# Routing step: granularity of the one-hot slot table handed from the Vector engine to the Tensor engine, and the length of the clock-keeping run before it

A Trainium2 kernel in raw Bass, reviewed for correctness before it was run.

## The reference

~~~python
import numpy as np
import jax
import jax.numpy as jnp
def _softmax(x, axis=-1):
    return jax.nn.softmax(x, axis=axis)
def _gelu(x):
    return jax.nn.gelu(x, approximate=True)
def _silu(x):
    return jax.nn.silu(x)
def _sigmoid(x):
    return jax.nn.sigmoid(x)
def _layernorm(x, axis=-1, eps=1e-05):
    m = jnp.mean(x, axis=axis, keepdims=True)
    v = jnp.var(x, axis=axis, keepdims=True)
    return (x - m) / jnp.sqrt(v + eps)
def _scatter_add(tgt, idx, src, axis=0):
    return tgt.at[idx].add(src)
def _segment_sum(src, seg, n):
    return jax.ops.segment_sum(src, seg, n)
kernel_name = 'mk_hybrid_d1_jaxref_r8_8c681b'
def setup_inputs(seed: int=0):
    np.random.seed(seed)
    _w = jnp.asarray
    def _L0_attn_a_setup():
        import jax, jax.numpy as jnp
        import numpy as np
        HEADS = 4
        DIM_HEAD = 32
        EPS = 1e-05
        key = jax.random.key(seed)
        ks = jax.random.split(key, 6)
        b, n, dim = (8, 512, 128)
        hidden = HEADS * DIM_HEAD
        x = jax.random.normal(ks[0], (b, n, dim), dtype=jnp.float32)
        gamma = jnp.ones((1, 1, dim), dtype=jnp.float32)
        beta = jnp.zeros((1, 1, dim), dtype=jnp.float32)
        w_qkv = jax.random.normal(ks[1], (dim, hidden * 3), dtype=jnp.float32) / np.sqrt(dim)
        w_out = jax.random.normal(ks[2], (hidden, dim), dtype=jnp.float32) / np.sqrt(hidden)
        b_out = jnp.zeros((dim,), dtype=jnp.float32)
        return {'x': x, 'gamma': gamma, 'beta': beta, 'w_qkv': w_qkv, 'w_out': w_out, 'b_out': b_out}
    _L0_attn_a_in = _L0_attn_a_setup()
    def _L0_attn_b_setup():
        import jax, jax.numpy as jnp
        import numpy as np
        D_MODEL = 128
        IDX_HEADS = 4
        IDX_DIM = 64
        TOP_K = 32
        def _rope(x):
            B, S, D = x.shape
            half = D // 2
            inv_freq = 1.0 / 10000.0 ** (jnp.arange(half, dtype=jnp.float32) / half)
            ang = jnp.arange(S, dtype=jnp.float32)[:, None] * inv_freq[None, :]
            cos, sin = (jnp.cos(ang), jnp.sin(ang))
            x1, x2 = (x[..., :half], x[..., half:])
            return jnp.concatenate([x1 * cos - x2 * sin, x1 * sin + x2 * cos], axis=-1)
        key = jax.random.key(seed)
        ks = jax.random.split(key, 11)
        B, S, D = (2, 512, D_MODEL)
        s = 0.02
        return {'x': jax.random.normal(ks[0], (B, S, D), dtype=jnp.float32), 'w_qkv': jax.random.normal(ks[1], (3 * D, D), dtype=jnp.float32) * s, 'b_qkv': jnp.zeros((3 * D,), dtype=jnp.float32), 'w_o': jax.random.normal(ks[2], (D, D), dtype=jnp.float32) * s, 'b_o': jnp.zeros((D,), dtype=jnp.float32), 'w_iq': jax.random.normal(ks[3], (IDX_HEADS * IDX_DIM, D), dtype=jnp.float32) * s, 'b_iq': jnp.zeros((IDX_HEADS * IDX_DIM,), dtype=jnp.float32), 'w_ik': jax.random.normal(ks[4], (IDX_DIM, D), dtype=jnp.float32) * s, 'b_ik': jnp.zeros((IDX_DIM,), dtype=jnp.float32), 'w_iw': jax.random.normal(ks[5], (IDX_HEADS, D), dtype=jnp.float32) * s, 'b_iw': jnp.zeros((IDX_HEADS,), dtype=jnp.float32)}
    _L0_attn_b_in = _L0_attn_b_setup()
    def _L0_ffn_setup():
        import jax, jax.numpy as jnp
        import numpy as np
        H, E, DFF = (128, 8, 512)
        key = jax.random.key(seed)
        ks = jax.random.split(key, 7)
        s = lambda *shape: 1.0 / np.sqrt(shape[-2] if len(shape) > 1 else shape[-1])
        x = jax.random.normal(ks[0], (2, 256, H), dtype=jnp.float32)
        Wr = jax.random.normal(ks[1], (H, E), dtype=jnp.float32) * (1.0 / np.sqrt(H))
        br = jnp.zeros((E,), dtype=jnp.float32)
        W1 = jax.random.normal(ks[2], (E, H, DFF), dtype=jnp.float32) * (1.0 / np.sqrt(H))
        b1 = jnp.zeros((E, DFF), dtype=jnp.float32)
        W2 = jax.random.normal(ks[3], (E, DFF, H), dtype=jnp.float32) * (1.0 / np.sqrt(DFF))
        b2 = jnp.zeros((E, H), dtype=jnp.float32)
        return {'x': x, 'Wr': Wr, 'br': br, 'W1': W1, 'b1': b1, 'W2': W2, 'b2': b2}
    _L0_ffn_in = _L0_ffn_setup()
    _d = {'L0_attn_a_x': _L0_attn_a_in['x'], 'L0_attn_a_gamma': _L0_attn_a_in['gamma'], 'L0_attn_a_beta': _L0_attn_a_in['beta'], 'L0_attn_a_w_qkv': _L0_attn_a_in['w_qkv'], 'L0_attn_a_w_out': _L0_attn_a_in['w_out'], 'L0_attn_a_b_out': _L0_attn_a_in['b_out'], 'L0_attn_b_w_qkv': _L0_attn_b_in['w_qkv'], 'L0_attn_b_b_qkv': _L0_attn_b_in['b_qkv'], 'L0_attn_b_w_o': _L0_attn_b_in['w_o'], 'L0_attn_b_b_o': _L0_attn_b_in['b_o'], 'L0_attn_b_w_iq': _L0_attn_b_in['w_iq'], 'L0_attn_b_b_iq': _L0_attn_b_in['b_iq'], 'L0_attn_b_w_ik': _L0_attn_b_in['w_ik'], 'L0_attn_b_b_ik': _L0_attn_b_in['b_ik'], 'L0_attn_b_w_iw': _L0_attn_b_in['w_iw'], 'L0_attn_b_b_iw': _L0_attn_b_in['b_iw'], 'L0_ffn_Wr': _L0_ffn_in['Wr'], 'L0_ffn_br': _L0_ffn_in['br'], 'L0_ffn_W1': _L0_ffn_in['W1'], 'L0_ffn_b1': _L0_ffn_in['b1'], 'L0_ffn_W2': _L0_ffn_in['W2'], 'L0_ffn_b2': _L0_ffn_in['b2']}
    _x0 = _d['L0_attn_a_x']
    _d['L0_attn_a_x'] = jax.random.normal(jax.random.fold_in(jax.random.key(seed), 1), (16, 256, 128), dtype=_x0.dtype)
    del _x0
    return _d
def reference(L0_attn_a_x, L0_attn_a_gamma, L0_attn_a_beta, L0_attn_a_w_qkv, L0_attn_a_w_out, L0_attn_a_b_out, L0_attn_b_w_qkv, L0_attn_b_b_qkv, L0_attn_b_w_o, L0_attn_b_b_o, L0_attn_b_w_iq, L0_attn_b_b_iq, L0_attn_b_w_ik, L0_attn_b_b_ik, L0_attn_b_w_iw, L0_attn_b_b_iw, L0_ffn_Wr, L0_ffn_br, L0_ffn_W1, L0_ffn_b1, L0_ffn_W2, L0_ffn_b2):
    def _L0_attn_a_ref(x, gamma, beta, w_qkv, w_out, b_out):
        import jax, jax.numpy as jnp
        import numpy as np
        HEADS = 4
        DIM_HEAD = 32
        EPS = 1e-05
        b, n, dim = x.shape
        mean = jnp.mean(x, axis=2, keepdims=True)
        var = jnp.var(x, axis=2, keepdims=True)
        xn = (x - mean) / jnp.sqrt(var + EPS) * gamma + beta
        qkv = jnp.einsum('bnc,ck->bnk', xn, w_qkv)
        q, k, v = jnp.split(qkv, 3, axis=2)
        def to_heads(t):
            return t.reshape(b, n, HEADS, DIM_HEAD)
        q, k, v = (to_heads(q), to_heads(k), to_heads(v))
        q = q * DIM_HEAD ** (-0.5)
        k = jax.nn.softmax(k, axis=1)
        context = jnp.einsum('bnhd,bnhe->bhde', k, v)
        out = jnp.einsum('bhde,bnhd->bnhe', context, q)
        out = out.reshape(b, n, HEADS * DIM_HEAD)
        out = jnp.einsum('bnk,kc->bnc', out, w_out) + b_out
        return out + x
    def _L0_attn_b_ref(x, w_qkv, b_qkv, w_o, b_o, w_iq, b_iq, w_ik, b_ik, w_iw, b_iw):
        import jax, jax.numpy as jnp
        import numpy as np
        D_MODEL = 128
        IDX_HEADS = 4
        IDX_DIM = 64
        TOP_K = 32
        def _rope(x):
            B, S, D = x.shape
            half = D // 2
            inv_freq = 1.0 / 10000.0 ** (jnp.arange(half, dtype=jnp.float32) / half)
            ang = jnp.arange(S, dtype=jnp.float32)[:, None] * inv_freq[None, :]
            cos, sin = (jnp.cos(ang), jnp.sin(ang))
            x1, x2 = (x[..., :half], x[..., half:])
            return jnp.concatenate([x1 * cos - x2 * sin, x1 * sin + x2 * cos], axis=-1)
        B, S, D = x.shape
        qkv = x @ w_qkv.T + b_qkv
        Q, K, V = jnp.split(qkv, 3, axis=-1)
        Q, K = (_rope(Q), _rope(K))
        iq = (x @ w_iq.T + b_iq).reshape(B, S, IDX_HEADS, IDX_DIM)
        ik = x @ w_ik.T + b_ik
        iw = x @ w_iw.T + b_iw
        head_scores = jax.nn.relu(jnp.einsum('bqhd,bkd->bhqk', iq, ik))
        index_scores = jnp.einsum('bhqk,bqh->bqk', head_scores, iw)
        k = min(TOP_K, S)
        _, top_idx = jax.lax.top_k(index_scores, k)
        mask = jnp.zeros((B, S, S), dtype=bool)
        mask = mask.at[jnp.arange(B)[:, None, None], jnp.arange(S)[None, :, None], top_idx].set(True)
        attn_bias = jnp.where(mask, 0.0, -jnp.inf)
        scale = 1.0 / np.sqrt(D).astype(np.float32)
        logits = jnp.einsum('bqd,bkd->bqk', Q, K) * scale + attn_bias
        attn = jax.nn.softmax(logits, axis=-1)
        attn_out = jnp.einsum('bqk,bkd->bqd', attn, V)
        return attn_out @ w_o.T + b_o
    def _L0_ffn_ref(x, Wr, br, W1, b1, W2, b2):
        import jax, jax.numpy as jnp
        import numpy as np
        H, E, DFF = (128, 8, 512)
        B, S, Hd = x.shape
        n_exp = W1.shape[0]
        xt = x.reshape(-1, Hd)
        logits = xt @ Wr + br
        probs = jax.nn.softmax(logits, axis=-1)
        gate = jnp.max(probs, axis=-1)
        idx = jnp.argmax(probs, axis=-1)
        h1 = jnp.maximum(jnp.einsum('th,ehf->etf', xt, W1) + b1[:, None, :], 0.0)
        ye = jnp.einsum('etf,efh->eth', h1, W2) + b2[:, None, :]
        onehot = jax.nn.one_hot(idx, n_exp, dtype=xt.dtype)
        y = jnp.einsum('te,eth->th', onehot, ye) * gate[:, None]
        return y.reshape(B, S, Hd)
    x = L0_attn_a_x
    x = x + _L0_attn_a_ref(_layernorm(x, axis=-1), L0_attn_a_gamma, L0_attn_a_beta, L0_attn_a_w_qkv, L0_attn_a_w_out, L0_attn_a_b_out)
    x = x + _L0_ffn_ref(_layernorm(x, axis=-1), L0_ffn_Wr, L0_ffn_br, L0_ffn_W1, L0_ffn_b1, L0_ffn_W2, L0_ffn_b2)
    x = x + _L0_attn_b_ref(_layernorm(x, axis=-1), L0_attn_b_w_qkv, L0_attn_b_b_qkv, L0_attn_b_w_o, L0_attn_b_b_o, L0_attn_b_w_iq, L0_attn_b_b_iq, L0_attn_b_w_ik, L0_attn_b_b_ik, L0_attn_b_w_iw, L0_attn_b_b_iw)
    x = x + _L0_ffn_ref(_layernorm(x, axis=-1), L0_ffn_Wr, L0_ffn_br, L0_ffn_W1, L0_ffn_b1, L0_ffn_W2, L0_ffn_b2)
    return x
_drawn_inputs = setup_inputs
def setup_inputs(seed=0):
    import zlib
    import numpy as np
    out = dict(_drawn_inputs(seed))
    spreads = {'L0_attn_a_gamma': (1.0, 0.2),
     'L0_attn_a_beta': (0.0, 0.1),
     'L0_attn_a_b_out': (0.0, 0.1),
     'L0_attn_b_b_qkv': (0.0, 0.541),
     'L0_attn_b_b_o': (0.0, 0.1),
     'L0_attn_b_b_iq': (0.0, 0.8),
     'L0_attn_b_b_ik': (0.0, 0.8),
     'L0_attn_b_b_iw': (0.0, 0.8),
     'L0_ffn_br': (0.0, 0.1),
     'L0_ffn_b1': (0.0, 0.284),
     'L0_ffn_b2': (0.0, 0.1)}
    factors = {'L0_attn_b_w_qkv': 6.513,
     'L0_attn_b_w_o': 3.758,
     'L0_attn_b_w_iq': 5.925,
     'L0_attn_b_w_ik': 6.482,
     'L0_attn_b_w_iw': 6.57}
    for name, (base, spread) in spreads.items():
        noise = np.random.default_rng([zlib.crc32(name.encode()), seed]).standard_normal(out[name].shape)
        drawn = base * np.exp(spread * noise) if base else spread * noise
        out[name] = jnp.asarray(drawn.astype(out[name].dtype))
    for name, factor in factors.items():
        out[name] = (out[name] * factor).astype(out[name].dtype)
    return out
~~~

## The kernel before

This version passed the check below.

Parts that the change does not touch are left out, as marked.

~~~python
from contextlib import ExitStack
import numpy as np
import concourse.bass as bass
from concourse import mybir
F32 = mybir.dt.float32
BF16 = mybir.dt.bfloat16
I32 = mybir.dt.int32
U32 = mybir.dt.uint32
ALU = mybir.AluOpType
ACT = mybir.ActivationFunctionType
AX = mybir.AxisListType
P = 128
B, S, D = 16, 256, 128
C = S // P
T = B * C
TOKENS = B * S
HEADS, DIM_HEAD = 4, 32
IDX_HEADS, IDX_DIM, TOP_K = 4, 64, 32
E, F = 8, 512
FC = F // P
NT = T + E - 1
RAISED = {0: (1,), 1: (2, 3), 2: (4,), 3: (5,), 4: (6,), 5: (7,)}
SHIFTED = {0: (0,), 1: (1,), 2: (2, 3), 3: (4,), 4: (5,), 5: (6,), 6: (7,)}
TURN, HEAD = 8, 8
LIST, EXPERTS = 32, 20
TE_LEN = 48
EARLY = 24
EPS = 1e-5
ROW = 2 * D + 1
NEG = -3.0e38
KEEP_SLOTS, KEEP_ROUTE, KEEP_RANK, KEEP_GATHER, KEEP_STATS, KEEP_START = 22, 28, 8, 44, 14, 12
AHEAD, SLOW = (3, 8), 12
MAGIC = 1.5 * 2.0**30
W1_AT, B1_AT, B2_AT, W2_AT = 0, F, F + FC, F + FC + D
W1_LEN, W_LEN = W2_AT, W2_AT + F
CONSTS = [("ident", P), ("blocks", P), ("ones", P), ("below", P), ("cos", S), ("sin", S), ("jth", TE_LEN),
          ("down", E), ("keep", E * T), ("step", E), ("part", 1)]
FIRST = 3 * P
CONST_AT, CONST_LEN = {}, 0
for _name, _len in CONSTS:
    CONST_AT[_name] = (CONST_LEN, CONST_LEN + _len)
    CONST_LEN += _len
def constant_table():
    half = D // 2
    inv = (1.0 / 10000.0 ** (np.arange(half, dtype=np.float32) / np.float32(half))).astype(np.float32)
    ang = (np.arange(S, dtype=np.float32)[:, None] * inv[None, :]).astype(np.float32)
    cos, sin = np.cos(ang).T, np.sin(ang).T
    rows = np.arange(P)
    t = {
        "ident": np.eye(P),
        "blocks": rows[:, None] // DIM_HEAD == rows[None, :] // DIM_HEAD,
        "below": np.where(rows[:, None] < rows[None, :], 0.0, -1.0),
        "ones": np.ones((P, P)),
        "cos": np.concatenate([cos, cos]),
        "sin": np.concatenate([-sin, sin]),
        "jth": np.broadcast_to(np.arange(TE_LEN) * P, (P, TE_LEN)),
        "down": np.broadcast_to(E - np.arange(E), (P, E)),
        "keep": np.broadcast_to(np.arange(E * T) % T != 0, (P, E * T)),
        "step": np.broadcast_to(np.arange(E) * P, (P, E)),
        "part": rows[:, None],
    }
    return np.concatenate([np.asarray(t[n], np.float32).reshape(P, -1) for n, _ in CONSTS], axis=1)
class Step:
    def __init__(self, base, unroll=1, turn=0):
        self.base, self.unroll, self.turn = base, unroll, turn
    def item(self, lag):
        return self.base - lag + self.unroll * self.turn
    def slot(self, lag, ring):
        return (self.base - lag) % ring
    def lap(self, lag, ring):
        return (self.base - lag) // ring + self.unroll // ring * self.turn
    def on(self, lag, items):
        return not isinstance(self.turn, int) or 0 <= self.base - lag < items
def steps(eng, items, lag, head, unroll, ahead=0):
    turns = (items - ahead - head) // unroll
    for s in range(head):
        yield Step(s)
    with eng.Fori(0, turns) as turn:
        for k in range(unroll):
            yield Step(head + k, unroll, turn)
    for s in range(head + turns * unroll, items + lag):
        yield Step(s)
def after(eng, sem, count):
    if not isinstance(count, int) or count > 0:
        eng.wait_ge(sem, count)
def alone(eng, sem, count, passed):
    if isinstance(count, int):
        after(eng, sem, count)
    else:
        eng.wait_ge(sem, count)
        eng.sem_inc(passed, 1)
def build(nc, x, w_attn, w_idx, w_experts, b1_cols, b2, w_router, cols, b_out, b_o, b_iw, b_r, consts, out):
    with ExitStack() as ctx:
        def sb(name, shape, dt=F32):
            return ctx.enter_context(nc.sbuf_tensor(name, shape, dt))
        def sem(name):
            return ctx.enter_context(nc.semaphore(name))
        def sems(name, n):
            return [sem(f"{name}{i}") for i in range(n)]
        bank = [ctx.enter_context(nc.psum_tensor(f"bank{i}", [P, 512], F32)) for i in range(8)]
        rows_dram = [nc.dram_tensor(f"rows{i}", [TOKENS, ROW], F32, kind="Internal").ap() for i in range(2)]
        x2_dram = nc.dram_tensor("x2", [TOKENS, D], F32, kind="Internal").ap()
        X = sb("X", [P, T, D])
        cst = sb("cst", [P, CONST_LEN])
        WE = sb("WE", [P, E, W_LEN])
        WA = sb("WA", [P, 4 * D])
        WR = sb("WR", [P, E])
        COL = sb("COL", [P, 10])
        WB = sb("WB", [P, 10 * D])
        WVO = sb("WVO", [P, D])
        bout_bc = sb("bout_bc", [P, D])
# ... lines 112 to 158 left out
        pb = sb("pb", [P, E])
        slot_tab = sb("slot_tab", [P, P, T], BF16)
        tile_tab = sb("tile_tab", [P, T, T], BF16)
        col128 = sb("col128", [P, T], BF16)
        tile_of = sb("tile_of", [P, T], BF16)
        place = sb("place", [P, T], BF16)
        oneh_slot = sb("oneh_slot", [P, P, T], BF16)
        is_tile = sb("is_tile", [P, T, T], BF16)
        oneh_tile = sb("oneh_tile", [P, 2, T, T], BF16)
# ... lines 168 to 179 left out
        G_RING = 4
# ... lines 181 to 222 left out
        for n in "ab":
            tails.append({k: sem(f"{n}t_{k}") for k in
                          ("x", "st", "xf", "T", "xfT", "R", "lg") + (("mv", "ve", "rs") if n == "a" else ())} | {
                          "store": sems(f"{n}t_store", 2), "rest": sem(f"{n}t_rest")})
        rt = {k: sem(f"r_{k}") for k in ("v", "sub", "exp", "exp0", "gate", "rank", "tot", "tab", "tiles", "part", "col", "slots",
                                        "inv", "idx", "te", "mask")}
        ffns = [{k: sem(f"f{n}_{k}") for k in
# ... lines 230 to 252 left out
        def _(sp):
# ... lines 254 to 279 left out
            def store_gates(n):
                for k, (lo, hi) in enumerate(((0, EARLY), (EARLY, T))):
                    sp.wait_ge(rt["gate"], 2 * n + k + 1)
                    sp.dma_start(rows_dram[n][lo * P:hi * P, 2 * D:ROW].rearrange("(c p) d -> p c d", p=P),
                                 gate[:, lo:hi].unsqueeze(2), allow_slow_non_contiguous=True).then_inc(tails[n]["rest"], 16)
            for st in steps(sp, B, 0, 4, 2):
                store_rows(0, st, 0, lambda b, r: X[:, tiles(b), :])
# ... lines 287 to 298 left out
        def _(pool):
# ... lines 300 to 302 left out
            pool.memset(mhalf[:, :, :], -0.5).then_inc(c_half, 1)
            pool.iota(slot_tab[:, :, :], [[-1, P], [0, T]], base=-1, channel_multiplier=0,
                      allow_small_or_imprecise_dtypes=True).then_inc(rt["tab"], 1)
            pool.iota(tile_tab[:, :, :], [[1, T], [0, T]], base=0, channel_multiplier=0,
# ... lines 307 to 311 left out
            def deviations(g, lo=0, hi=per):
                cs = slice(g * per + lo, g * per + hi)
                pool.wait_ge(a_var, g + 1)
                pool.tensor_tensor(r1[:, :, cs], v1[:, :, cs], mhalf[:, :, lo:hi], ALU.pow).then_inc(a_pow, 1)
            deviations(0, 0, C)
            deviations(0, C)
# ... lines 318 to 324 left out
            for st in steps(pool, B, 3, 7, 4, ahead=1):
                for g in RAISED.get(st.base, ()):
                    deviations(g)
                if st.on(1, B):
# ... lines 329 to 331 left out
                    pool.tensor_tensor(xres[r][:, :, :], xres[r][:, :, :],
                                       bout_bc[:, :].unsqueeze(1).to_broadcast([P, C, D]), ALU.add).then_inc(a_xres, 1)
                if st.on(3, B):
                    rstd(tails[0], vpe3, mv3, rs3, st.item(3), st.slot(3, 2))
# ... lines 336 to 387 left out
            for s in range(B + 2):
                b, r = s, s % 2
                if b < B:
                    after(pool, tails[1]["xf"], b - 2)
                    pool.wait_ge(b_["pje"], 8 * b + 7)
                    pool.tensor_tensor(qk[r][:, 0:2, :], qk[r][:, 0:2, :], const("cos").unsqueeze(1).to_broadcast([P, 2, S]),
                                       ALU.mult).then_inc(b_["rp"], 1)
                    pool.tensor_tensor(qk[r][:, 2:4, :], qk[r][:, 2:4, :], const("sin").unsqueeze(1).to_broadcast([P, 2, S]),
                                       ALU.mult).then_inc(b_["rp"], 1)
                    add_heads(b, r, 0)
# ... lines 398 to 404 left out
                if b < B:
                    after(pool, tails[1]["xf"], b - 1)
                    pool.wait_ge(b_["xb"], b + 1)
                    pool.tensor_tensor(X[:, b * C:(b + 1) * C, :], X[:, b * C:(b + 1) * C, :],
                                       bo_bc[:, :].unsqueeze(1).to_broadcast([P, C, D]), ALU.add).then_inc(b_["xo"], 1)
            experts_pool(1)
        @block.tensor
        def _(pe):
# ... lines 413 to 427 left out
                for c in range(C):
                    mm = pe.transpose(where[:, c * P:(c + 1) * P], xf[r][:, c, :], ident)
                mm.then_inc(t["T"], 1)
            pe.wait_ge(ld_c, 48)
            keep_clock(KEEP_START, bank[7][:, 0:P])
            for st in steps(pe, B, 6, 7, 4, ahead=1):
                b, r = st.item(0), st.slot(0, 2)
                if st.on(0, B):
                    pe.wait_ge(a_xa, b + 1)
                    after(pe, a_xaT, b)
                    for c in range(C):
                        mm = pe.transpose(bank[2][:, c * P:(c + 1) * P], xa[r][:, c, :], ident)
                    mm.then_inc(a_T, 1)
                if st.on(1, B):
                    p, q = st.item(1), st.slot(1, 2)
                    pe.wait_ge(a_exp, p + 1)
                    after(pe, a_ek, p)
                    for c in range(C):
                        mm = pe.transpose(bank[5][:, c * P:(c + 1) * P], ekT[q][:, c * P:(c + 1) * P], ident)
                    mm.then_inc(a_ekT, 1)
                if st.on(2, B):
                    p, q = st.item(2), st.slot(2, 2)
                    pe.wait_ge(a_cm, p + 1)
                    pe.matmul(bank[3][:, D:2 * D], cm[q][:, :], WA[:, 3 * D:4 * D], start=True, stop=True).then_inc(a_G, 1)
                if st.base == 6:
                    pe.wait_ge(ld_w, 64)
                if st.base >= B + 2:
                    if st.on(5, B):
                        keep_clock(3, bank[1][:, 0:P])
                        turn_xf(0, st.item(5), st.slot(5, 2), late(st.item(5)), 1)
                if st.on(6, B):
                    router(0, st.item(6), st.slot(6, 2), late(st.item(6))[:, S:S + C * E],
                           int(st.base >= B + 4))
                if st.on(0, B):
                    k = st.slot(0, 4)
                    pe.wait_ge(a_xaT, b + 1)
                    after(pe, a_exp, b)
                    pe.matmul(bank[0][:, 0:S], WA[:, D:2 * D], xaT[k][:, :], start=True, stop=True).then_inc(a_K, 1)
                    after(pe, a_va, b)
                    for c in range(C):
                        mm = pe.matmul(bank[1][:, c * D:(c + 1) * D], xaT[k][:, c * P:(c + 1) * P],
                                       WA[:, 2 * D:3 * D], start=True, stop=True)
                    mm.then_inc(a_V, 1)
                if st.on(2, B):
                    p, q = st.item(2), st.slot(2, 2)
                    pe.wait_ge(a_Gs, p + 1)
                    after(pe, a_Hs, p)
                    pe.matmul(bank[7][:, 0:D], WA[:, 0:D], Gs[q][:, :], start=True, stop=True).then_inc(a_H, 1)
                if st.on(5, B) and st.base < B + 2:
                    turn_xf(0, st.item(5), st.slot(5, 2), bank[6])
                if st.on(1, B):
                    p, q = st.item(1), st.slot(1, 2)
                    pe.wait_ge(a_ek, p + 1)
                    pe.wait_ge(a_va, p + 1)
                    after(pe, a_Gs, p)
                    for c in range(C):
                        mm = pe.matmul(bank[3][:, 0:D], va[q][:, c, :], ek[q][:, c, :], start=(c == 0), stop=(c == C - 1))
                    mm.then_inc(a_ctx, 1)
                if st.on(2, B):
                    p, q = st.item(2), st.slot(2, 2)
                    pe.wait_ge(a_Hs, p + 1)
                    after(pe, tails[0]["x"], p)
                    for c in range(C):
                        mm = pe.matmul(bank[4][:, c * D:(c + 1) * D], xaT[st.slot(2, 4)][:, c * P:(c + 1) * P], Hs[q][:, :],
                                       start=True, stop=True)
                    mm.then_inc(a_out, 1)
            def route_tensor(n):
                keep_clock(KEEP_RANK, bank[1][:, 0:P])
                pe.wait_ge(rt["rank"], n + 1)
                pe.matmul(bank[0][:, 0:E], const("below"), incl[:, :, T - 1], start=True, stop=True)
                pe.matmul(bank[0][:, E:2 * E], ones, incl[:, :, T - 1], start=True, stop=True).then_inc(rt["tot"], 1)
                if n == 0:
                    pe.wait_ge(ld_wb, 48)
                    pe.wait_ge(b_["row"], 1)
                    pe.matmul(bank[3][:, 0:D], bv_rep[:, :], WB[:, 7 * D:8 * D], start=True, stop=True)
                    pe.matmul(bank[4][:, 0:D], WB[:, 8 * D:9 * D], WB[:, 7 * D:8 * D], start=True, stop=True).then_inc(b_["wvo"], 1)
                keep_clock(KEEP_SLOTS, bank[2][:, 0:P])
                pe.wait_ge(rt["part"], n + 1)
                pe.wait_ge(rt["col"], n + 1)
                for c in range(T):
                    if c % (T // 2) == 0:
                        pe.wait_ge(rt["slots"], 2 * n + c // (T // 2) + 1)
                    mm = pe.matmul(bank[1][:, 0:2 * T].rearrange("p (a j) -> p a j", a=2), oneh_slot[:, :, c],
                                   oneh_tile[:, :, :, c], start=(c == 0), stop=(c == T - 1))
                mm.then_inc(rt["inv"], 1)
                keep_clock(KEEP_ROUTE, bank[2][:, 0:P])
            def experts_tensor(n):
                f = ffns[n]
                pe.wait_ge(rt["te"], n + 1)
                for s in range(NT + 2):
                    st = Step(s)
                    if s == 0:
                        tile = loaded(mybir.EngineType.PE, ti, 0, LIST, T - 1)
                        expert = loaded(mybir.EngineType.PE, te, 0, EXPERTS, E - 1)
                    if s - 1 == LIST:
                        tile = loaded(mybir.EngineType.PE, ti, LIST, NT - LIST, T - 1)
                    if s - 2 == EXPERTS:
                        expert = loaded(mybir.EngineType.PE, te, EXPERTS, NT - EXPERTS, E - 1)
                    if st.on(0, T):
                        j, r = st.item(0), st.slot(0, 2)
                        g = st.slot(0, G_RING)
                        pe.wait_ge(f["g"][g], 16 * (st.lap(0, G_RING) + 1))
                        after(pe, f["xgT"], j - 1)
                        pe.transpose(bank[6 + r][:, 0:P], xg[:, j, 0:D], ident).then_inc(f["T"], 1)
                    if st.on(1, NT):
                        j, r = st.item(1), st.slot(1, 2)
                        pe.wait_ge(f["xgT"], min(j + 1, T))
                        pe.wait_ge(f["w1"], j + 1)
                        after(pe, f["hA"], 2 * (j - 1))
                        after(pe, f["hV"], 2 * (j - 1))
                        moving = xgT[:, bass.ds(tile[(s - 1) % LIST], 1), :].rearrange("p a d -> p (a d)")
                        for k in range(FC):
                            mm = pe.matmul(bank[r + 2 * (k // 2)][:, k % 2 * P:(k % 2 + 1) * P],
                                           w1[st.slot(1, 4)][:, k * P:(k + 1) * P], moving, start=True, stop=True)
                            if k % 2:
                                mm.then_inc(f["H"], 1)
                    if st.on(2, NT):
                        j, r = st.item(2), st.slot(2, 2)
                        pe.wait_ge(f["hA"], 2 * (j + 1))
                        pe.wait_ge(f["hV"], 2 * (j + 1))
                        after(pe, f["yb"], j - 1)
                        for k in range(FC):
                            mm = pe.matmul(bank[4 + r][:, 0:D], hT[r][:, k, :],
                                           WE[:, bass.ds(expert[(s - 2) % EXPERTS], 1), W2_AT + k * D:W2_AT + (k + 1) * D
                                              ].rearrange("p a d -> p (a d)"), start=(k == 0), stop=(k == FC - 1))
                        mm.then_inc(f["Y"], 1)
            route_tensor(0)
            experts_tensor(0)
            pe.wait_ge(ffns[0]["y"], NT)
            pe.wait_ge(b_["vo"], 2)
            keep_clock(KEEP_GATHER, bank[4][:, 0:P])
            pe.wait_ge(b_["x"][0], 16 * C)
            keep_clock(KEEP_STATS, bank[4][:, 0:P])
            def turn_rows(b, r):
                pe.wait_ge(b_["xb"], b + 1)
                for c in range(C):
                    mm = pe.transpose(bank[4][:, c * P:(c + 1) * P], xb[r][:, c, :], ident)
                mm.then_inc(b_["T"], 1)
            turn_rows(0, 0)
            for st in (Step(s) for s in range(B + 4)):
                def project(pair):
                    b, r = st.item(0), st.slot(0, 2)
                    after(pe, b_["pje"], 8 * b + 2 * (pair - 1))
                    for i in (2 * pair, 2 * pair + 1):
                        to = bank[2 + pair % 2][:, i % 2 * S:(i % 2 + 1) * S]
                        if i < 7:
                            mm = pe.matmul(to, WB[:, i * D:(i + 1) * D], xbT[r][:, :], start=True, stop=True)
                        else:
                            for c in range(C):
                                mm = pe.matmul(to[:, c * D:(c + 1) * D], xbT[r][:, c * P:(c + 1) * P], WVO[:, :],
                                               start=True, stop=True)
                    mm.then_inc(b_["pj"], 1)
                def turn_probabilities(b, r, c):
                    pe.wait_ge(b_["exp"], C * b + c + 1)
                    for k in range(C):
                        mm = pe.transpose(bank[4][:, c * S + k * P:c * S + (k + 1) * P], pr[r][:, c, k * P:(k + 1) * P], ident)
                    return mm
                def index_scores(c):
                    b, r = st.item(0), st.slot(0, 2)
                    for h in range(IDX_HEADS):
                        lo = IDX_DIM * (h % 2)
                        if h < 2:
# ... lines 590 to 843 left out
        def _(dve):
# ... lines 845 to 867 left out
            def coefficients(g):
                cs = slice(g * per, (g + 1) * per)
                dve.wait_ge(a_pow, g + 2)
                dve.tensor_scalar(xs[:, 0, cs], r1[:, 0, cs], 1.0, None, ALU.add)
                dve.scalar_tensor_tensor(xs[:, 1, cs], mv1[:, cs, 0], -1.0, r1[:, 0, cs], ALU.mult, ALU.mult).then_inc(a_coef, 1)
            def variances(g):
                cs = slice(g * per, (g + 1) * per)
                dve.wait_ge(ld_x[g // 2], 16)
                for c in range(g * per, (g + 1) * per):
# ... lines 877 to 882 left out
                dve.wait_ge(a_stat, 2 * g + 2)
                dve.tensor_scalar(v1[:, 0, cs], mv1[:, cs, 1], EPS, None, ALU.add)
                dve.tensor_scalar(v1[:, 1, cs], mv1[:, cs, 1], 1.0 + EPS, EPS * EPS, ALU.mult, ALU.add).then_inc(a_var, 1)
            def twice_normal(b, r):
                after(dve, a_T, b - 1)
# ... lines 888 to 898 left out
            def route_differences(n, k):
                lo, hi = ((0, EARLY), (EARLY, T))[k]
                every = lambda a: a[:, lo:hi].unsqueeze(2).to_broadcast([P, hi - lo, E])
                dve.wait_ge(tails[n]["lg"], hi // C)
                link(dve.tensor_tensor(r_a[:, lo:hi, :], logits[:, lo:hi, :],
                                       br_bc[:, :].unsqueeze(1).to_broadcast([P, hi - lo, E]), ALU.add))
                link(dve.tensor_reduce(v(0)[:, lo:hi], r_a[:, lo:hi, :], AX.X, ALU.max))
                dve.tensor_tensor(r_a[:, lo:hi, :], r_a[:, lo:hi, :], every(v(0)), ALU.subtract).then_inc(rt["sub"], 1)
            def route_choices(n, k):
                lo, hi = ((0, EARLY), (EARLY, T))[k]
                every = lambda a: a[:, lo:hi].unsqueeze(2).to_broadcast([P, hi - lo, E])
                dve.wait_ge(rt["exp"], 2 * n + k + 1)
                link(dve.scalar_tensor_tensor(r_c[:, lo:hi, :], r_b[:, lo:hi, :], exp0[:, :],
                                              const("down").unsqueeze(1).to_broadcast([P, hi - lo, E]), ALU.is_equal, ALU.mult))
                link(dve.tensor_reduce(v(1)[:, lo:hi], r_c[:, lo:hi, :], AX.X, ALU.max))
                link(dve.tensor_tensor(oh[:, :, lo:hi].rearrange("p e t -> p t e"), r_c[:, lo:hi, :], every(v(1)), ALU.is_equal))
# ... lines 915 to 923 left out
            for st in steps(dve, B, 4, 7, 4, ahead=1):
                b, r = st.item(0), st.slot(0, 2)
                if st.base == 0:
                    variances(1)
                for g in SHIFTED.get(st.base, ()):
                    coefficients(g)
                if st.on(2, B):
                    p, q = st.item(2), st.slot(2, 2)
                    dve.wait_ge(a_exp, p + 1)
                    after(dve, a_Gs, p - 1)
                    dve.reciprocal(einv[q][:, :], esum[st.slot(2, 4)][:, :]).then_inc(a_einv, 1)
                if st.on(3, B):
                    n, m = st.item(3), st.slot(3, 2)
                    alone(dve, tails[0]["x"], n + 1, passed["dve"])
                    alone(dve, tails[0]["mv"], n, passed["dve"])
                    spread(tails[0], lambda c: one_tile(n, c), stat3)
                if st.on(2, B):
                    dve.wait_ge(a_G, p + 1)
                    dve.wait_ge(a_einv, p + 1)
                    after(dve, a_H, p - 1)
                    dve.tensor_scalar(Gs[q][:, :], bank[3][:, D:2 * D], einv[q][:, :], float(DIM_HEAD) ** -0.5,
                                      ALU.mult, ALU.mult).then_inc(a_Gs, 1)
                if st.on(3, B):
                    aggregate(tails[0], stat3, mv3, n, m, tails[0]["xf"], n - 1)
                if st.on(0, B):
                    dve.wait_ge(a_K, b + 1)
                    after(dve, a_exp, b - 1)
                    dve.tensor_reduce(kneg[r][:, :], bank[0][:, 0:S], AX.X, ALU.max, negate=True).then_inc(a_kneg, 1)
                if st.on(-1, B):
                    twice_normal(st.item(-1), st.slot(-1, 2))
                if st.base == 0:
                    variances(2)
                    variances(3)
                if st.on(4, B):
                    n, m = st.item(4), st.slot(4, 2)
                    after(dve, tails[0]["store"][m], 32 * st.lap(4, 2))
                    after(dve, tails[0]["T"], n - 1)
                    normalise(tails[0], "xf", lambda c: one_tile(n, c), xf[m], mv3, rs3, n, m)
                if st.on(1, B):
                    p, q = st.item(1), st.slot(1, 2)
                    dve.wait_ge(a_ctx, p + 1)
                    after(dve, a_G, p - 1)
                    dve.tensor_tensor(cm[q][:, :], bank[3][:, 0:D], const("blocks"), ALU.mult).then_inc(a_cm, 1)
                if st.base == 1:
                    variances(4)
                if st.base == B + 1:
                    dve.wait_ge(ld_wb, 48)
                    dve.wait_ge(rt["exp0"], 1)
                    route_differences(0, 0)
                if st.on(2, B):
                    p, q = st.item(2), st.slot(2, 2)
                    dve.wait_ge(a_out, p + 1)
                    dve.wait_ge(a_xres, p + 1)
                    dve.tensor_tensor(X[:, tiles(p), :], bank[4][:, 0:S].rearrange("p (c d) -> p c d", c=C),
                                      xres[q][:, :, :], ALU.add).then_inc(tails[0]["x"], 1)
                if st.base in (2, 3, 4):
                    variances(st.base + 3)
            def route_vector(n):
                route_differences(n, 1)
                route_choices(n, 1)
                dve.tensor_tensor_scan(incl[:, :, :].rearrange("p e t -> p (e t)"), const("keep"),
                                       oh[:, :, :].rearrange("p e t -> p (e t)"), 0.0, ALU.mult, ALU.add).then_inc(rt["rank"], 1)
                route_gates(n, 1)
                over_t = lambda a: a.unsqueeze(2).to_broadcast([P, E, T])
                dve.wait_ge(rt["tot"], n + 1)
                link(dve.tensor_tensor_scan(cum[:, :], ones[:, 0:E], bank[0][:, E:2 * E], 0.0, ALU.mult, ALU.add))
                link(dve.tensor_tensor(pb[:, :], cum[:, :], bank[0][:, 0:E], ALU.add))
                link(dve.tensor_tensor(rr[:, :, :], incl[:, :, :], over_t(pb[:, :]), ALU.add))
                link(dve.tensor_tensor(rr[:, :, :], rr[:, :, :], oh[:, :, :], ALU.mult))
                link(dve.tensor_reduce(v(3), rr[:, :, :].rearrange("p e t -> p t e"), AX.X, ALU.add))
                link(dve.tensor_scalar(v(4), v(3), -(P / 2 + 0.5), MAGIC, ALU.add, ALU.add))
                link(dve.tensor_scalar(tile_of[:, :], v(4), MAGIC, 1.0 / P, ALU.subtract, ALU.mult))
                if n == 0:
                    dve.wait_ge(rt["tab"], 4)
                dve.tensor_tensor(is_tile[:, :, :], tile_tab[:, :, :], tile_of[:, :].unsqueeze(1).to_broadcast([P, T, T]),
                                  ALU.is_equal).then_inc(rt["tiles"], 1)
                link(dve.scalar_tensor_tensor(place[:, :], v(4), MAGIC, v(3), ALU.subtract, ALU.subtract))
                dve.wait_ge(rt["tiles"], n + 1)
                dve.tensor_tensor(oneh_tile[:, 1, :, :], is_tile[:, :, :], col128[:, :].unsqueeze(1).to_broadcast([P, T, T]),
                                  ALU.mult).then_inc(rt["col"], 1)
                for g in range(2):
                    cs = slice(g * T // 2, (g + 1) * T // 2)
                    dve.tensor_tensor(oneh_slot[:, :, cs], slot_tab[:, :, cs], place[:, cs].unsqueeze(1).to_broadcast([P, P, T // 2]),
                                      ALU.is_equal).then_inc(rt["slots"], 1)
                first = lambda a: a.unsqueeze(1).to_broadcast([P, TE_LEN, E - 1])
                last = lambda a: a.unsqueeze(2).to_broadcast([P, TE_LEN, E - 1])
                link(dve.tensor_scalar(edge[:, :], cum[:, :], -(P / 2 - 0.5), MAGIC, ALU.add, ALU.add))
                link(dve.tensor_scalar(edge[:, :], edge[:, :], MAGIC - P, float(TOKENS), ALU.subtract, ALU.min))
                link(dve.tensor_tensor(edge[:, :], edge[:, :], const("step"), ALU.add))
                link(dve.tensor_tensor(after_e[:, :, :], last(const("jth")), first(edge[:, 0:E - 1]), ALU.is_ge))
                link(dve.tensor_reduce(te_f[:, :], after_e[:, :, :], AX.X, ALU.add))
                link(dve.scalar_tensor_tensor(ti_f[:, :], const("jth"), 1.0 / P, te_f[:, :], ALU.mult, ALU.subtract))
                dve.tensor_copy(te[:, :], te_f[0:1, :])
                dve.tensor_scalar(ti[:, :], ti_f[0:1, :], float(T - 1), None, ALU.min).then_inc(rt["te"], 1)
                dve.wait_ge(rt["inv"], n + 1)
                link(dve.tensor_reduce(idxf[:, :], bank[1][:, 0:2 * T].rearrange("p (a j) -> p j a", a=2), AX.X, ALU.add))
                dve.tensor_copy(gidx[:, :], idxf[:, :]).then_inc(rt["idx"], 1)
                link(dve.tensor_scalar(slot_f[:, :], ti_f[:, :], float(P), const("part"), ALU.mult, ALU.add))
                link(dve.tensor_tensor(after_e[:, :, :], last(slot_f[:, :]), first(cum[:, 0:E - 1]), ALU.is_ge))
                link(dve.tensor_reduce(es_f[:, :], after_e[:, :, :], AX.X, ALU.add))
                dve.tensor_tensor(mine[:, :], es_f[:, :], te_f[:, :], ALU.is_equal).then_inc(rt["mask"], 1)
                if n == 0:
                    dve.tensor_scalar(pidx[:, :], v(3), -1.0, None, ALU.add).then_inc(rt["mask"], 1)
            def experts_vector(n):
                f = ffns[n]
                dve.wait_ge(rt["mask"], 2 * n + (2 if n == 0 else 1))
                dve.wait_ge(rt["te"], n + 1)
                tile = loaded(mybir.EngineType.DVE, ti, 0, LIST, T - 1)
                for st in incidences(dve, 2):
                    s = st.base
                    if s - 2 == LIST:
                        tile = loaded(mybir.EngineType.DVE, ti, s - 2, min(LIST, NT - (s - 2)), T - 1)
                    if st.on(2, NT):
                        j, r = st.item(2), st.slot(2, 2)
                        at = bass.ds(tile[(s - 2) % LIST], 1)
                        dve.wait_ge(f["H"], 2 * (j + 1))
                        after(dve, f["y"], j - 1)
                        dve.tensor_tensor(gm[r][:, :], xg[:, at, 2 * D:ROW].rearrange("p a d -> p (a d)"),
                                          mine[:, bass.ds(j, 1)], ALU.mult).then_inc(f["gm"], 1)
                    if st.on(1, NT):
                        j, r = st.item(1), st.slot(1, 2)
                        dve.wait_ge(f["w1"], j + 1)
                        dve.wait_ge(f["H"], 2 * (j + 1))
                        after(dve, f["Y"], j - 1)
                        for k in range(FC // 2, FC):
                            dve.tensor_scalar(hT[r][:, k, :], bank[2 + r][:, k % 2 * P:(k % 2 + 1) * P],
                                              w1[st.slot(1, 4)][:, B1_AT + k:B1_AT + k + 1], 0.0,
                                              ALU.add, ALU.max).then_inc(f["hV"], 1)
                    if st.on(2, NT):
                        j, r = st.item(2), st.slot(2, 2)
                        dve.wait_ge(f["Y"], j + 1)
                        dve.tensor_tensor(yb[r][:, :], bank[4 + r][:, 0:D], w1[st.slot(2, 4)][:, B2_AT:B2_AT + D],
                                          ALU.add).then_inc(f["yb"], 1)
                        dve.wait_ge(f["gm"], j + 1)
                        dve.wait_ge(f["yb"], j + 1)
                        after(dve, f["y"], j)
                        acc = xg[:, at, D:2 * D].rearrange("p a d -> p (a d)")
                        dve.scalar_tensor_tensor(acc, yb[r][:, :], gm[r][:, :], acc, ALU.mult, ALU.add).then_inc(f["y"], 1)
            route_choices(0, 0)
            route_gates(0, 0)
            route_vector(0)
            experts_vector(0)
            scale = float(D) ** -0.5
            def spread_x2(st):
                b, r = st.item(-2), st.slot(-2, 2)
                alone(dve, b_["x"][r], 16 * C * (st.lap(-2, 2) + 1), passed["dve"])
                alone(dve, b_["mv"], b, passed["dve"])
                for c in range(C):
                    dve.bn_stats(stat2[:, c, :], one_tile(b, c)).then_inc(b_["st"], 1)
            def spread_x3(st):
                b = st.item(2)
                alone(dve, tails[1]["x"], b + 1, passed["dve"])
                for c in range(C):
                    dve.bn_stats(stat2[:, C + c, :], one_tile(b, c)).then_inc(tails[1]["st"], 1)
            def aggregate_both(st):
                u, r = st.item(0), st.slot(0, 2)
                after(dve, tails[1]["xf"], u - 3)
                if st.on(-2, B):
                    alone(dve, b_["st"], C * (u + 3), passed["dve"])
                if st.on(2, B):
                    alone(dve, tails[1]["st"], C * (u - 1), passed["dve"])
                for c in range(2 * C):
                    if st.on(-2, B) if c < C else st.on(2, B):
# ... lines 1087 to 1094 left out
            def index_weights(b, r):
                dve.wait_ge(b_["pj"], 5 * (b + 1))
                dve.tensor_tensor(iw[r][:, :, :], bank[5][:, S:S + C * IDX_HEADS].rearrange("p (c h) -> p c h", c=C),
                                  biw_bc[:, :].unsqueeze(1).to_broadcast([P, C, IDX_HEADS]), ALU.add).then_inc(b_["iwe"], 1)
            def attended(st):
                b, r = st.item(2), st.slot(2, 2)
# ... lines 1101 to 1187 left out
def kernel(**inputs):
# ... lines 1189 to 1225 left out
    aps = {k: nc.dram_tensor(k, v.shape, mybir.dt.from_np(v.dtype), kind="ExternalInput").ap() for k, v in arrays.items()}
    out = nc.dram_tensor("out", (TOKENS, D), F32, kind="ExternalOutput").ap()
# ... lines 1228 to 1231 left out
~~~

## The change

The routing step inverts the token-to-slot permutation with 32 accumulating matmuls whose stationary operands are columns of `oneh_slot`. The change builds that table in four slices of eight columns instead of two of sixteen, so the Tensor engine can start after a quarter of the Vector work and follow the rest slice by slice. Because the matmuls start earlier, the run of dummy matmuls that keeps the PE clock up beforehand is shortened from 22 to 18.

~~~diff
--- before.py
+++ after.py
@@ -27,9 +27,9 @@
 EARLY = 24
 EPS = 1e-5
 ROW = 2 * D + 1
 NEG = -3.0e38
-KEEP_SLOTS, KEEP_ROUTE, KEEP_RANK, KEEP_GATHER, KEEP_STATS, KEEP_START = 22, 28, 8, 44, 14, 12
+KEEP_SLOTS, KEEP_ROUTE, KEEP_RANK, KEEP_GATHER, KEEP_STATS, KEEP_START = 18, 28, 8, 44, 14, 12
 AHEAD, SLOW = (3, 8), 12
 MAGIC = 1.5 * 2.0**30
 W1_AT, B1_AT, B2_AT, W2_AT = 0, F, F + FC, F + FC + D
 W1_LEN, W_LEN = W2_AT, W2_AT + F
@@ -504,10 +504,10 @@
                 keep_clock(KEEP_SLOTS, bank[2][:, 0:P])
                 pe.wait_ge(rt["part"], n + 1)
                 pe.wait_ge(rt["col"], n + 1)
                 for c in range(T):
-                    if c % (T // 2) == 0:
-                        pe.wait_ge(rt["slots"], 2 * n + c // (T // 2) + 1)
+                    if c % (T // 4) == 0:
+                        pe.wait_ge(rt["slots"], 4 * n + c // (T // 4) + 1)
                     mm = pe.matmul(bank[1][:, 0:2 * T].rearrange("p (a j) -> p a j", a=2), oneh_slot[:, :, c],
                                    oneh_tile[:, :, :, c], start=(c == 0), stop=(c == T - 1))
                 mm.then_inc(rt["inv"], 1)
                 keep_clock(KEEP_ROUTE, bank[2][:, 0:P])
@@ -1000,11 +1000,11 @@
                 link(dve.scalar_tensor_tensor(place[:, :], v(4), MAGIC, v(3), ALU.subtract, ALU.subtract))
                 dve.wait_ge(rt["tiles"], n + 1)
                 dve.tensor_tensor(oneh_tile[:, 1, :, :], is_tile[:, :, :], col128[:, :].unsqueeze(1).to_broadcast([P, T, T]),
                                   ALU.mult).then_inc(rt["col"], 1)
-                for g in range(2):
-                    cs = slice(g * T // 2, (g + 1) * T // 2)
-                    dve.tensor_tensor(oneh_slot[:, :, cs], slot_tab[:, :, cs], place[:, cs].unsqueeze(1).to_broadcast([P, P, T // 2]),
+                for g in range(4):
+                    cs = slice(g * T // 4, (g + 1) * T // 4)
+                    dve.tensor_tensor(oneh_slot[:, :, cs], slot_tab[:, :, cs], place[:, cs].unsqueeze(1).to_broadcast([P, P, T // 4]),
                                       ALU.is_equal).then_inc(rt["slots"], 1)
                 first = lambda a: a.unsqueeze(1).to_broadcast([P, TE_LEN, E - 1])
                 last = lambda a: a.unsqueeze(2).to_broadcast([P, TE_LEN, E - 1])
                 link(dve.tensor_scalar(edge[:, :], cum[:, :], -(P / 2 - 0.5), MAGIC, ALU.add, ALU.add))
~~~

## The check

The check is the build for the chip, then a run in the instruction-level simulator with its race detector on. The run must end, and the outputs must be finite and agree with the reference within bounds. The ways it can end:

A. it passes
B. a data race: two accesses to the same memory (SBUF, PSUM or DRAM) that nothing orders, a PSUM bank conflict among them
C. a semaphore race: a wait that different increments can meet, or an increment or clear that is not ordered with a wait and can change what the wait sees
D. deadlock or hang: instructions wait on each other for ever, whether the build finds the cycle, the simulator stops, or the run times out
E. NaN or inf turns up in an output or on the way
F. wrong values: finite, but they differ from the reference by more than the check allows
G. a read of memory that was never written or still holds another tile's data, or an access out of bounds
H. the build refuses the kernel: no space, an operand or instruction that the hardware rules do not allow, or a check of the builder such as low-precision accumulation
I. the chip stops the program with an error

## The review, before the run

**Semaphore counts on `rt["slots"]`.** This is where such a change most easily goes wrong. `T = B * C` is 32, so `T // 4` is 8.
- The Vector side runs `for g in range(4)` with one `.then_inc(rt["slots"], 1)` each: four per routing pass, eight over both.
- The Tensor side waits at c = 0, 8, 16, 24 for `4 * n + c // (T // 4) + 1`. That is 1, 2, 3, 4 for n = 0 and 5, 6, 7, 8 for n = 1.
- The last increment of pass 0 is 4 and the first wait of pass 1 is 5, so a leftover count cannot release pass 1 early.
- Only Vector increments the semaphore in the code shown, in program order, and both sides are unrolled Python. No loop trip can make two increments satisfy one wait.

**Slices.** `slice(g * T // 4, (g + 1) * T // 4)` parses as `(g * T) // 4`, giving 0:8, 8:16, 16:24, 24:32. All 32 columns are covered once. The `place` operand broadcasts to `[P, P, T // 4]`, which matches `oneh_slot[:, :, cs]` and `slot_tab[:, :, cs]`. Matmul c reads column c, which lies in slice c // 8, exactly the slice waited for.

**Concurrent read and write of `oneh_slot`.** The PE reads `oneh_slot[:, :, c]`, one bf16 every 64 bytes, while Vector writes the next slice into the same rows. The bytes are disjoint but interleaved. The earlier version overlapped the same way, with 32-byte runs beside the columns being read. The new runs are 16 bytes. A detector that compares real access patterns sees no overlap. One that rounds to coarser blocks could report a conflict, so this place deserves the least trust.

**Reuse in pass 1.** Vector overwrites `oneh_slot` for n = 1 only after it passed `dve.wait_ge(rt["inv"], n + 1)` in pass 0. That increment hangs on the last of the 32 matmuls, so every read is finished.

**Inputs of the compare.** `place` is written under `link(...)`, as other dependent Vector results are, and `wait_ge(rt["tiles"], n + 1)` and the `oneh_tile` multiply follow before the first slice. The Trainium skill's VectorE page says program order alone does not make a same-engine read-after-write safe; this ordering is untouched. `slot_tab` is covered by `dve.wait_ge(rt["tab"], 4)` in pass 0 and is not rewritten in the code shown.

**Moving operand.** The PE still waits on `rt["part"]` and `rt["col"]` before the first matmul, so both halves of `oneh_tile` are complete.

**PSUM.** The group in `bank[1]` opens with `start=(c == 0)` and closes at `c == T - 1`. Four waits instead of two fall inside it, but no other matmul is issued there. The PSUM page of the Trainium skill warns against a second opening matmul in the same bank and quadrant; none exists between c = 0 and c = 31. Vector reads the bank only after `rt["inv"]`. The dummy runs just before and just after the group use `bank[2]`.

**`KEEP_SLOTS` 18.** It only sets the number of dummy matmuls. No count in view depends on it, and the real waits follow it. Fewer dummies can change timing but remove no ordering.

**Deadlock.** Vector waits for nothing between the four slices, so the PE is always released. Vector's later wait on `rt["inv"]` comes after all four.

**Numerics and build.** The same comparisons yield the same 0/1 values and the matmul order is unchanged. Slices start 16 bytes apart and the operand ranks are the same, so alignment and shape rules hold.

**Remaining doubt.** A left-out line could also wait on `rt["slots"]` with the old factor of two. `oneh_slot` has one visible reader, the PE. The Scalar engine's natural handshakes are `tiles` and `part`, and the gathers follow `idx`, so a further waiter has no evident purpose.

Chances: A 93%, B 3%, C 1%, D 1%, E 0.3%, F 1%, G 0.3%, H 0.3%, I 0.1%.

Forecast: A

## The result

The version passed the check. It also gave the right result on a Trainium2 chip.

## An earlier try

An earlier version of this change failed with a data race:

~~~text
RaceCondition: Single-core race (core 0)
READ(oneh_slot) without proper synchronization with prior op WRITE(oneh_slot) which is DVE instruction #333, but this READ is only synchronized with DVE instructions through #332.
Prior Instruction I-10975 : DVE TensorTensor out=[dt.bfloat16@oneh_slot_set+8:[[4096, 128], [32, 128], [1, 8]]] in=[dt.bfloat16@slot_tab_set+8:[[4096, 128], [32, 128], [1, 8]], dt.bfloat16@place_set+8:[[32, 128], [0, 128], [1, 8]]] op=AluOpType.is_equal  update:S[r_slots]++1
Current Instruction I-2027 :  PE Matmult out=[dt.float32@bank1_set:[[512, 128], [1, 64]]] in=[dt.bfloat16@oneh_tile_set+8:[[2048, 128], [32, 64]], dt.bfloat16@oneh_slot_set+8:[[4096, 128], [32, 128]]] start_tensor_calc=False stop_tensor_calc=False tile_size=(128, 128) tile_position=(0, 0) 
~~~

From that version to this one:

~~~diff
--- before.py
+++ after.py
@@ -22,19 +22,19 @@
 RAISED = {0: (1,), 1: (2, 3), 2: (4,), 3: (5,), 4: (6,), 5: (7,)}
 SHIFTED = {0: (0,), 1: (1,), 2: (2, 3), 3: (4,), 4: (5,), 5: (6,), 6: (7,)}
 TURN, HEAD = 8, 8
 LIST, EXPERTS = 32, 20
 TE_LEN = 48
 EARLY = 24
 EPS = 1e-5
 ROW = 2 * D + 1
 NEG = -3.0e38
-KEEP_SLOTS, KEEP_ROUTE, KEEP_RANK, KEEP_GATHER, KEEP_STATS, KEEP_START = 22, 28, 8, 44, 14, 12
+KEEP_SLOTS, KEEP_ROUTE, KEEP_RANK, KEEP_GATHER, KEEP_STATS, KEEP_START = 18, 28, 8, 44, 14, 12
 AHEAD, SLOW = (3, 8), 12
 MAGIC = 1.5 * 2.0**30
 W1_AT, B1_AT, B2_AT, W2_AT = 0, F, F + FC, F + FC + D
 W1_LEN, W_LEN = W2_AT, W2_AT + F
 CONSTS = [("ident", P), ("blocks", P), ("ones", P), ("below", P), ("cos", S), ("sin", S), ("jth", TE_LEN),
           ("down", E), ("keep", E * T), ("step", E), ("part", 1)]
 FIRST = 3 * P
 CONST_AT, CONST_LEN = {}, 0
 for _name, _len in CONSTS:
@@ -499,19 +499,19 @@
                 if n == 0:
                     pe.wait_ge(ld_wb, 48)
                     pe.wait_ge(b_["row"], 1)
                     pe.matmul(bank[3][:, 0:D], bv_rep[:, :], WB[:, 7 * D:8 * D], start=True, stop=True)
                     pe.matmul(bank[4][:, 0:D], WB[:, 8 * D:9 * D], WB[:, 7 * D:8 * D], start=True, stop=True).then_inc(b_["wvo"], 1)
                 keep_clock(KEEP_SLOTS, bank[2][:, 0:P])
                 pe.wait_ge(rt["part"], n + 1)
                 pe.wait_ge(rt["col"], n + 1)
                 for c in range(T):
-                    if c % (T // 2) == 0:
+                    if c % (T // 4) == 0:
                         pe.wait_ge(rt["slots"], 4 * n + c // (T // 4) + 1)
                     mm = pe.matmul(bank[1][:, 0:2 * T].rearrange("p (a j) -> p a j", a=2), oneh_slot[:, :, c],
                                    oneh_tile[:, :, :, c], start=(c == 0), stop=(c == T - 1))
                 mm.then_inc(rt["inv"], 1)
                 keep_clock(KEEP_ROUTE, bank[2][:, 0:P])
             def experts_tensor(n):
                 f = ffns[n]
                 pe.wait_ge(rt["te"], n + 1)
                 for s in range(NT + 2):
~~~

## Which parts matter

Each of these was run through the same check:

- the change without its part at lines 31 to 31 (from `KEEP_SLOTS, KEEP_ROUTE, KEEP_RANK, KEEP_GATHER, KEEP_STATS, KEEP_START`) of the kernel before: passed the check
- the change without its part at lines 508 to 509 (from `if c % (T // 2) == 0:`) of the kernel before: failed with a data race ("RaceCondition: Single-core race (core 0) / READ(oneh_slot) without proper synchronization with prior op WRITE(oneh_slot) which is DVE instruction #333, but this READ is only synchronized with DVE instructions through #332. / Prior Instruction I-10967 : DVE TensorTensor out=[dt.bfloat16@oneh_slot_set+8:[[4096, 128], [32, 128], [1, 8]]] in=[dt.bfloat16@slot_tab_set+8:[[4096, 128], [32, 128], [1, 8]], dt.bfloat16@place_set+8:[[32, 128], [0, 128], [1, 8]]] op=AluOpType.is_equal  update:S[r_slots]++1")
- the change without its part at lines 1004 to 1006 (from `for g in range(2):`) of the kernel before: deadlocked ("DeadlockException: Deadlock detected! / simulate(): machine quiescent with 49 timeline(s) still parked — deadlock: /   core 0 I-10987: parked on SemWait { wait: SyncWait { sync_type: semaphore, id: 171, ant_name: Some("r_inv"), wait_mode: sem_ge_imm, wait_value: Some(1), wait_reg: None }, receive_overhead_ns: 7 }")

## Why

The change splits one producer loop on Vector and one consumer loop on the PE, joined slice by slice by `rt["slots"]`. It holds because slice count, wait positions and wait targets all changed together.

**Columns against counts.** `T` is 32. Vector writes columns 0 to 7, 8 to 15, 16 to 23 and 24 to 31, with one `.then_inc(rt["slots"], 1)` each. The PE tests `c % (T // 4) == 0`, so it waits at c = 0, 8, 16 and 24 for `4 * n + c // (T // 4) + 1`. In pass 0 the targets are 1 to 4, and in pass 1 they are 5 to 8. Each matmul therefore runs after the slice that holds its column.

**The wait positions decide.** The earlier try had the new target but kept `if c % (T // 2) == 0:`. It waited only at c = 0 (count 1) and c = 16 (count 3). Columns 8 to 15 were read after count 1, although slice 1 is the second increment.

The tool stopped at that point. The write covers `oneh_slot_set+8` and the reading matmul takes `oneh_slot_set+8` with `oneh_tile_set+8`, which is c = 8. The read was synchronized through DVE instruction #332, while the write is #333. Leaving out the change at lines 508 to 509 gave the same race with the write at the same offset, since the old form also waits only at 0 and 16.

**The number of increments decides too.** With the old two-slice writer and the new waits, the run deadlocked. In code order, the PE in `route_tensor(0)` passes its waits for 1 and 2, then asks for 3 at c = 16. The increment of `rt["inv"]` hangs on the last matmul, after that wait.

Vector in `route_vector(0)` makes its two increments and goes on to `dve.wait_ge(rt["inv"], n + 1)`. Its next increments of `slots` belong to pass 1, behind that wait. So Vector waits for the PE's last matmul, and the PE waits for an increment Vector can no longer reach. The message fits: a timeline parked on `r_inv` with wait value 1.

**Pass 1 reuse.** Vector rewrites `oneh_slot` in pass 1 only after waiting for `rt["inv"]` in pass 0, which comes after all 32 reads. The `4 * n` base also matters. With `2 * n`, the first two targets of pass 1 would be 3 and 4, already met by pass 0. That slip alone was not run.

**Neighbouring columns.** While the PE reads columns 0 to 7, nothing orders it against Vector's writes of slices 1 to 3. Those bytes are disjoint. The detector's printed patterns are exact strides (`[32, 128]` for the read, runs of 8 for the write). In the earlier try its complaint is at c = 8, although c = 0 to 7 were no better ordered against the later slices. The passing run confirms that this interleaving is accepted.

**The PSUM group.** Three of the four waits sit inside one accumulation in `bank[1]`; the one at c = 0 comes before its opening matmul. No other PE matmul is issued between `start=(c == 0)` and `stop=(c == T - 1)`, and Vector reads the bank after `rt["inv"]`.

**`KEEP_SLOTS`.** Keeping 22 instead of 18 also passed, and no wait or count in the code shown depends on this number.

The evidence does not settle whether four slices are faster, nor whether 18 dummy matmuls are the right number. No timing is shown.

## On a chip

The simulator pass leaves open whether the PE can read single columns while Vector writes adjacent 16-byte runs of the same rows; the result on a Trainium2 chip was right, and the Trainium skill's SBUF page gives the PE read ports of its own. Whether 18 dummy matmuls keep the PE clock up is a question of speed that rests on the skill's TensorE page and was not measured in anything shown.

## The review in hindsight

The forecast was right. The deciding step was listing the waits as positions as well as values: "The Tensor side waits at c = 0, 8, 16, 24", followed by "Matmul c reads column c, which lies in slice c // 8, exactly the slice waited for." That is the exact property the earlier try lacked, where the targets were already written for four slices but the positions were still 0 and 16.

The deadlock paragraph also named the right pair: Vector's wait on `rt["inv"]` comes after all its increments of `slots`. The run with the two-slice writer shows what happens when those increments are too few.

The least-trusted place was the interleaved reads and writes of `oneh_slot`. The doubt about a detector that rounds to coarser blocks is closed by the passing run and by the exact patterns in the race message. The statement that fewer dummies remove no ordering agrees with the runs: 18 and 22 both passed. One small slip shows in the review and did not affect the forecast: it puts four waits inside the PSUM group, but the wait at c = 0 comes before the opening matmul, so three are inside.

## What to carry to other kernels

When a hand-off is split into finer slices, three things must agree: the number of increments, the loop positions at which the consumer waits, and the target at each position. List the consumer's waits as pairs of position and value, and check that every index read is covered by the last wait before it. Too few wait positions gave a data race here even with targets written for the new slices, and too few increments gave a deadlock. Check also that the base for a second pass equals the total count of the first.
